# A change to a kernel

A Trainium2 kernel in raw Bass. Each change is traced through the code before it is run; then its result is given, and at the end why.

## The inputs

From the reference program:

~~~python
kernel_name = 'mk_gnn_preln_d4_gnn_r32_be0a08'
~~~

The reference program's inputs, by name, type and shape:

~~~text
x: float32 [3125, 128]
src: int32 [103125]
dst: int32 [103125]
edge_attr_64: float32 [103125, 64]
edge_type_16: int32 [103125]
edge_weight1: float32 [103125, 1]
node_type_8: int32 [3125]
node_vec1: float32 [3125, 1]
L0_gnn_msg_W1: float32 [256, 128]
L0_gnn_msg_b1: float32 [128]
L0_gnn_msg_W2: float32 [128, 128]
L0_gnn_msg_b2: float32 [128]
L0_gnn_upd_W1: float32 [256, 128]
L0_gnn_upd_b1: float32 [128]
L0_gnn_upd_W2: float32 [128, 128]
L0_gnn_upd_b2: float32 [128]
L0_gnn_att_W1: float32 [256, 128]
L0_gnn_att_b1: float32 [128]
L0_gnn_att_W2: float32 [128, 1]
L0_gnn_att_b2: float32 [1]
L0_gnn_glb_W: float32 [128, 128]
L0_gnn_glb_b: float32 [128]
L1_gnn_eps: float32 []
L1_gnn_W1: float32 [128, 128]
L1_gnn_b1: float32 [128]
L1_gnn_gamma: float32 [128]
L1_gnn_beta: float32 [128]
L1_gnn_W2: float32 [128, 128]
L1_gnn_b2: float32 [128]
L2_gnn_type_emb: float32 [8, 128]
L2_gnn_Wk: float32 [256, 128]
L2_gnn_Wq: float32 [256, 128]
L2_gnn_Wv: float32 [256, 128]
L2_gnn_rel_scale: float32 [16, 8]
L2_gnn_Wo: float32 [128, 128]
L2_gnn_bo: float32 [128]
L2_gnn_Wskip: float32 [256, 128]
L2_gnn_gamma: float32 [128]
L2_gnn_beta: float32 [128]
L3_gnn_Wq: float32 [128, 128]
L3_gnn_bq: float32 [128]
L3_gnn_Wk: float32 [128, 128]
L3_gnn_bk: float32 [128]
L3_gnn_Wv: float32 [128, 128]
L3_gnn_bv: float32 [128]
L3_gnn_We: float32 [64, 8]
L3_gnn_be: float32 [8]
L3_gnn_Wc1: float32 [1, 32]
L3_gnn_bc1: float32 [32]
L3_gnn_Wc2: float32 [32, 8]
L3_gnn_bc2: float32 [8]
L3_gnn_Wd1: float32 [1, 16]
L3_gnn_bd1: float32 [16]
L3_gnn_Wd2: float32 [16, 8]
L3_gnn_bd2: float32 [8]
L3_gnn_Wo: float32 [128, 128]
L3_gnn_bo: float32 [128]
L3_gnn_gamma: float32 [128]
L3_gnn_beta: float32 [128]
~~~

## The kernel

This version passes the check below. Parts that the changes do not touch are left out, as marked.

~~~python
import numpy as np
import concourse.bass as bass
from concourse import mybir
from contextlib import ExitStack
f32 = mybir.dt.float32
i32 = mybir.dt.int32
bf16 = mybir.dt.bfloat16
ALU = mybir.AluOpType
ACT = mybir.ActivationFunctionType
AX = mybir.AxisListType
P = 128
N = 3125
E = 103125
F = 128
NB = -(-N // P)
NP = NB * P
H = 8
DH = F // H
NC = -(-E // P)
TAIL = E - (NC - 1) * P
NV = -(-((E + NB * (P - 1)) // P) // 16) * 16
ROWS = NV * P
PADHI = 30
ds = bass.ds
# ... lines 25 to 27 left out
        self.nc, self.ctx, self.sems = nc, ctx, []
# ... lines 29 to 35 left out
    def sb(self, name, shape, dt=f32):
        return self.ctx.enter_context(self.nc.sbuf_tensor(name, shape, dt))
    def sem(self, name):
        self.sems.append(self.nc.alloc_semaphore(name=name))
        return self.sems[-1]
    def psum(self, name, shape):
        return self.ctx.enter_context(self.nc.psum_tensor(name, shape, f32))
    def dram(self, name, shape, dt=f32):
        return self.nc.dram_tensor(name, shape, dt, kind="Internal").ap()
def constants(nc, top):
    k = {}
    k["ones"] = top.sb("ones", [P, P])
# ... lines 48 to 51 left out
    k["ident"] = top.sb("ident", [P, P])
    k["tri"] = top.sb("tri", [P, P])
    k["before"] = top.sb("before", [P, P])
    k["iota"] = top.sb("iota", [P, P])
    k["iota_bf"] = top.sb("iota_bf", [P, P], bf16)
    k["part"] = top.sb("part", [P, 1])
# ... lines 58 to 60 left out
        block = ctx.enter_context(nc.Block())
# ... lines 62 to 83 left out
def load_keys(nc, k, key_in, key_col, lo_col, key_row, lo_row, ps, tag):
    NT = -(-NC // P)
# ... lines 86 to 88 left out
        rows = c.sb("key_rows" + tag, [P, NT, P])
# ... lines 90 to 95 left out
        turned = c.sem("keys_turned" + tag)
        stored = c.sem("keys_stored" + tag)
        block = ctx.enter_context(nc.Block())
# ... lines 99 to 124 left out
        def _(pe):
            pe.wait_ge(cast, 4)
            for t in range(NT):
                nc.tensor.transpose(ps[:, t, 0:P], rows[:, t, :], k["ident"][:, :]).then_inc(turned, 1)
                nc.tensor.transpose(ps[:, t, P:2 * P], lo_f[:, t, :], k["ident"][:, :]).then_inc(turned, 1)
W_REC = 2 + 3 * H
# ... lines 131 to 143 left out
        self.nc, self.k, self.a, self.feat, self.ps = nc, k, a, feat, ps
# ... lines 145 to 152 left out
        self.bias = c.sb("term_bias", [P, 3, H])
        self.zeroed, self.weights = c.sem("zeroed"), c.sem("term_weights")
        self.arrived = [c.sem(f"attr_in{j}") for j in range(2)]
        self.rows_in = [c.sem(f"term_rows_in{j}") for j in range(2)]
        self.types_in = [c.sem(f"term_types_in{j}") for j in range(2)]
        self.hots, self.hidden = c.sem("type_hots"), c.sem("dist_hidden")
        self.turned, self.moved = c.sem("attr_turned"), c.sem("attr_moved")
        self.done, self.kept = c.sem("terms_done"), c.sem("terms_kept")
        self.admitted, self.let = c.sem("loads_admitted"), c.sem("turns_admitted")
# ... lines 162 to 171 left out
    def load(self, sp, i, j, whole=True):
        G, n = self.G, self.G * P if whole else self.TAIL_EDGES
        at = (i * (2 * G) + j * G) * P
# ... lines 175 to 194 left out
        nc.vector.tensor_scalar(self.type_of[:, :], self.k["part"][:, :], float(-self.TYPE0), None, ALU.add).then_inc(self.zeroed, 1)
# ... lines 196 to 205 left out
        at = i * (2 * self.G) + j * self.G
# ... lines 207 to 219 left out
        product = self.nc.tensor.transpose(self.ps[0:ATTR, 6 + j, q * P:(q + 1) * P], self.raw[:, j, q, :], self.k["ident"][:, :])
# ... lines 221 to 239 left out
        at = slice(self.HID0, self.HID1)
# ... lines 241 to 246 left out
def sort_edges(nc, k, key_col, lo_col, fields, rec, chunk_block, ps, scratch, tag, a=None, feat=None):
# ... lines 248 to 264 left out
            hots = s.sem("hots" + tag)
# ... lines 266 to 281 left out
                        nc.vector.tensor_tensor(onehot_lo[:, j, :, :], k["iota"][:, None, :].to_broadcast([P, GC, P]),
                                                lo_col[:, ds(at, GC)].rearrange("p (c o) -> p c o", o=1).to_broadcast([P, GC, P]),
                                                ALU.is_equal)
                        nc.vector.tensor_tensor(onehot_hi[:, j, :, :], k["iota"][:, None, 0:NB].to_broadcast([P, GC, NB]),
                                                hi_col[:, ds(at, GC)].rearrange("p (c o) -> p c o", o=1).to_broadcast([P, GC, NB]),
                                                ALU.is_equal).then_inc(hots, 1)
# ... lines 288 to 303 left out
            tot = s.sb("tot" + tag, [P, NB], i32)
            chunks = s.sb("chunks" + tag, [P, NB])
            upto = s.sb("upto" + tag, [P, NB])
            first = s.sb("first" + tag, [P, NB])
# ... lines 308 to 314 left out
            def _(pool):
                nc.gpsimd.iota(iota_v[:, :], [[1, NV]], base=0, channel_multiplier=0,
                               allow_small_or_imprecise_dtypes=True).then_inc(made, 1)
# ... lines 318 to 327 left out
                nc.vector.tensor_tensor_scan(upto[:, :], k["ones"][:, 0:NB], chunks[:, :], 0.0, ALU.mult, ALU.add).then_inc(step, 1)
# ... lines 329 to 342 left out
                nc.tensor.matmul(ps[:, 1, 0:NB], k["ones"][:, :], hist[:, :], start=True, stop=True).then_inc(step, 1)
                nc.tensor.matmul(ps[:, 2, 0:NB], k["tri"][:, :], hist[:, :], start=True, stop=True).then_inc(step, 1)
                pe.wait_ge(step, 9)
                nc.tensor.transpose(ps[0:NB, 3, 0:P], first[:, :], k["ident"][:, :]).then_inc(step, 1)
                pe.wait_ge(step, 12)
                for j in range(2):
                    last = nc.tensor.matmul(ps[0:1, 4 + j, 0:NV // 2], k["ones"][0:NB, 0:1],
                                            reached[:, j * (NV // 2):(j + 1) * (NV // 2)], start=True, stop=True)
# ... lines 351 to 373 left out
            placed = s.sem("placed" + tag)
            chain = s.sem("chain" + tag)
            packed = s.sem("packed" + tag)
            admitted = s.sem("admitted" + tag)
# ... lines 378 to 410 left out
                    nc.vector.tensor_tensor(hot_lo[:, j, 0:n, :], k["iota"][:, None, :].to_broadcast([P, n, P]),
                                            lo_col[:, ds(at, n)].rearrange("p (c o) -> p c o", o=1).to_broadcast([P, n, P]), ALU.is_equal)
                    nc.vector.tensor_tensor(hot_hi[:, j, 0:n, :], k["iota"][:, None, 0:NB].to_broadcast([P, n, NB]),
                                            hi_col[:, ds(at, n)].rearrange("p (c o) -> p c o", o=1).to_broadcast([P, n, NB]), ALU.is_equal)
                    nc.vector.tensor_scalar(hot_lo_t[:, j, 0:n, :], lrow[:, j, 0:n, :], k["part"][:, 0:1], None, ALU.is_equal).then_inc(hots, 1)
                    for g in range(n):
                        last = nc.vector.scalar_tensor_tensor(junk[:, j, g, 0:P], krow[:, j, g, :], key_col[:, ds(at + g, 1)], k["before"][:, :],
                                                              ALU.is_equal, ALU.mult, accum_out=inside[:, j, g:g + 1])
# ... lines 419 to 423 left out
                        last = nc.vector.scalar_tensor_tensor(junk[:, j, g, P:P + NB], k["iota"][:, 0:NB], hi_col[:, ds(at + g, 1)], ps[:, 2 + (j * G + g) % 4, 0:NB],
                                                              ALU.is_equal, ALU.mult, accum_out=base[:, j, g:g + 1])
# ... lines 426 to 470 left out
                nc.tensor.matmul(ps[:, 0, 0:NB], k["ident"][:, :], start[:, :], start=True, stop=True,
                                 skip_group_check=True).then_inc(counted, 1)
# ... lines 473 to 541 left out
def sorted_index(nc, k, rec, src_i, loc, loc_row, ps, tag):
    NT = -(-NV // P)
# ... lines 544 to 550 left out
        turned = c.sem("loc_turned" + tag)
        moved = c.sem("loc_moved" + tag)
        stored = c.sem("loc_stored" + tag)
        block = ctx.enter_context(nc.Block())
# ... lines 555 to 572 left out
        def _(pe):
            pe.wait_ge(split, 1)
            for t in range(NT):
                w = min(P, NV - t * P)
                nc.tensor.transpose(ps[0:w, t, 0:P], loc[:, t * P:t * P + w], k["ident"][:, :]).then_inc(turned, 1)
# ... lines 578 to 586 left out
    def col(name, src, n=P):
# ... lines 588 to 616 left out
    w["kv_h"] = top.sb("w_kv_h", [P, 2 * F])
    w["kv_t"] = top.sb("w_kv_t", [P, 2 * F])
# ... lines 619 to 642 left out
        block = ctx.enter_context(nc.Block())
        @block.sync
        def _(sp):
            for dst, src in jobs:
                sp.dma_start(dst, src).then_inc(loaded, 16)
            sp.wait_ge(loaded, 16 * len(jobs))
    return w
def wide(ps):
    return ps[:, :, :].rearrange("p b n -> p (b n)")
# ... lines 652 to 657 left out
        zeroed, loaded, turned = c.sem("x_zeroed"), c.sem("x_loaded"), c.sem("x_turned")
        block = ctx.enter_context(nc.Block())
        @block.sync
        def _(sp):
            sp.dma_start(raw[:, 0:NB - 1, :], x_in[0:(NB - 1) * P, :].rearrange("(t p) f -> p t f", p=P)).then_inc(loaded, 16)
            sp.wait_ge(zeroed, 1)
            sp.dma_start(raw[0:LAST, NB - 1, :], x_in[(NB - 1) * P:N, :]).then_inc(loaded, 16)
        @block.tensor
        def _(pe):
            pe.wait_ge(loaded, 32)
            for t in range(NB):
                last = nc.tensor.transpose(wide(ps)[:, t * P:(t + 1) * P], raw[:, t, :], k["ident"][:, :])
            last.then_inc(turned, 1)
        @block.vector
        def _(dve):
            nc.vector.memset(raw[:, NB - 1, :], 0.0).then_inc(zeroed, 1)
            dve.wait_ge(turned, 1)
            nc.vector.tensor_copy(xt[:, :], wide(ps)[:, 0:NP])
# ... lines 676 to 741 left out
        def _(sp):
            if dram is not None:
                sp.wait_ge(kept, NB)
                sp.dma_start(dram.rearrange("(t p) f -> p t f", p=P), dest[:, :, 0:width]).then_inc(stored, 16)
                sp.wait_ge(stored, 16)
# ... lines 747 to 749 left out
def load_blocks(nc, chunk_block, at, n, most):
    return nc.values_load_multi_w_load_instructions(chunk_block[0:1, ds(at, n)], engines=[mybir.EngineType.PE],
                                                    min_val=0, max_val=most, skip_runtime_bounds_check_because=
                                                    "sort_edges counts the node blocks begun: 1 to NB, less one")[1]
# ... lines 754 to 757 left out
def attention_messages(nc, k, w, g, table, here, ps, tag):
    with ExitStack() as ctx:
# ... lines 760 to 863 left out
        def _(pe):
# ... lines 865 to 882 left out
            def half_step(now, before):
                if now is not None:
                    blocks = load_blocks(nc, g["block"], now[0] * CH + now[1] * U, U, NB - 1)
                    pe.wait_ge(hots, now[0] * 2 + (now[1] + 3))
# ... lines 887 to 899 left out
def collect(nc, k, ps, acc_t, sums, n_sums, tag, scale=None):
    with ExitStack() as ctx:
        c = Core(nc, ctx)
        rows = c.sb("acc_rows" + tag, [P, NP])
        out, ready, turned = c.sem("acc_out" + tag), c.sem("acc_ready" + tag), c.sem("acc_turned" + tag)
        block = ctx.enter_context(nc.Block())
        @block.vector
        def _(dve):
            if n_sums:
                nc.vector.tensor_copy(sums[:, :], wide(ps)[:, NP:NP + n_sums]).then_inc(out, 1)
            else:
                dve.sem_inc(out, 1)
            nc.vector.tensor_copy(rows[:, :], wide(ps)[:, 0:NP]).then_inc(out, 1)
            if scale is not None:
                dve.wait_ge(out, 2)
                scale(dve, rows, out)
            dve.wait_ge(turned, 1)
# ... lines 917 to 923 stand in the diff
def global_vector(nc, k, w, ht, glob, ps):
    with ExitStack() as ctx:
        c = Core(nc, ctx)
        mean = c.sb("node_mean", [P, 1])
        meaned, scaled, ready = c.sem("meaned"), c.sem("mean_scaled"), c.sem("glob_ready")
        block = ctx.enter_context(nc.Block())
        @block.vector
        def _(dve):
            nc.vector.tensor_reduce(mean[:, :], ht[:, 0:N], AX.X, ALU.add).then_inc(meaned, 1)
            dve.wait_ge(meaned, 1)
            nc.vector.tensor_scalar(mean[:, :], mean[:, :], 1.0 / N, None, ALU.mult).then_inc(scaled, 1)
        @block.tensor
        def _(pe):
            pe.wait_ge(scaled, 1)
            nc.tensor.matmul(ps[:, 0, 0:1], w["glb_w"][:, :], mean[:, :], start=True, stop=True).then_inc(ready, 1)
        @block.scalar
        def _(act):
            act.wait_ge(ready, 1)
            nc.scalar.activation(glob[:, :], ps[:, 0, 0:1], ACT.Relu, bias=w["glb_b"][:, 0:1])
def update_nodes(nc, k, w, ht, acc_t, sums, glob, ps, tag):
    with ExitStack() as ctx:
        c = Core(nc, ctx)
        bias = c.sb("msg_bias" + tag, [P, NB, F])
# ... lines 947 to 952 left out
        def _(dve):
            nc.vector.tensor_tensor(bias[:, :, :], w["msg_b2"][:, None, :].to_broadcast([P, NB, F]),
                                    sums[:, 0:NB].rearrange("p (t o) -> p t o", o=1).to_broadcast([P, NB, F]), ALU.mult).then_inc(biased, 1)
# ... lines 956 to 980 left out
        def _(act):
            act.wait_ge(hid_made, 1)
            nc.scalar.activation(hid[:, :], wide(ps)[:, 0:NP], ACT.Relu, bias=w["upd_b1"][:, 0:1]).then_inc(hid_kept, 1)
def add_into(nc, xt, terms, tag):
    with ExitStack() as ctx:
        c = Core(nc, ctx)
        added = c.sem("x_added" + tag)
        block = ctx.enter_context(nc.Block())
        @block.vector
        def _(dve):
            for n, term in enumerate(terms):
                if n:
                    dve.wait_ge(added, n)
                nc.vector.tensor_tensor(xt[:, :], xt[:, :], term, ALU.add).then_inc(added, 1)
STEPS0 = 2
def layer0(nc, k, w, g, table, xt, ps):
    with ExitStack() as ctx:
        c = Core(nc, ctx)
        ht = c.sb("ht0", [P, NP])
# ... lines 1000 to 1002 left out
        for step in range(STEPS0):
            tag = f"0{step}"
            with ExitStack() as rctx:
                r = Core(nc, rctx)
                here = r.sb("here" + tag, [P, NB, 2 * F])
# ... lines 1008 to 1010 left out
            with ExitStack() as rctx:
                r = Core(nc, rctx)
                acc_t = r.sb("acc_t" + tag, [P, NP])
                sums = r.sb("att_sums" + tag, [P, NB])
# ... lines 1015 to 1125 left out
def edge_products(nc, k, g, table, wide_row, here, width, got, spool, ps, tag, terms=None):
    with ExitStack() as ctx:
# ... lines 1128 to 1141 left out
        CH = 2 * U
        PR = U // 2
# ... lines 1144 to 1183 left out
        def _(dve):
# ... lines 1185 to 1192 left out
            def combine(i, j):
                at = i * CH + j * U
                def heads(m):
                    dve.wait_ge(multiplied, i * (2 * PR) + (2 * PR + j * PR + m + 1))
                    nc.vector.tensor_reduce(got[:, ds(at + 2 * m, 2), 0, :], prod[:, j, 2 * m:2 * m + 2, :].rearrange("p q (h d) -> p q h d", h=H),
                                            AX.X, ALU.add).then_inc(summed, 1)
                for m in range(PR):
# ... lines 1200 to 1205 left out
                    nc.vector.tensor_tensor(prod[:, j, 2 * m:2 * m + 2, :], there[:, j, 2 * m:2 * m + 2, 0:F], bank[:, :, 0:F],
                                            ALU.mult).then_inc(multiplied, 1)
# ... lines 1208 to 1210 left out
                nc.vector.tensor_copy(idx[:, j, :], g["src"][:, ds(at + CH, U)]).then_inc(indexed, 1)
# ... lines 1212 to 1221 left out
        def _(pe):
            pe.sem_inc(spread, 2 * PR)
            def target_rows(i, j):
                blocks = load_blocks(nc, g["block"], i * CH + j * U, U, NB - 1)
                pe.wait_ge(hots, i * 2 + (j + 3))
                for m in range(PR):
                    pe.wait_ge(multiplied, i * (2 * PR) + (2 * PR + j * PR + m))
                    for q in (2 * m, 2 * m + 1):
                        last = nc.tensor.matmul(ps[:, WORK, (q % 2) * width:(q % 2 + 1) * width], hot_t[:, j, q * P:(q + 1) * P],
                                                here[:, :, :].rearrange("p t f -> p (t f)")[:, ds(blocks[q] * width, width)],
                                                start=True, stop=True, skip_group_check=True)
                    last.then_inc(spread, 1)
# ... lines 1234 to 1324 stand in the diff
        c = Core(nc, ctx)
        kind = c.sb("node_kind", [T, NP], i32)
        hot = c.sb("node_kind_hot", [T, NP])
        padded, loaded, hotted, made = c.sem("kind_padded"), c.sem("kind_loaded"), c.sem("kind_hot"), c.sem("tet_made")
        block = ctx.enter_context(nc.Block())
        @block.sync
        def _(sp):
            sp.wait_ge(padded, 1)
            sp.dma_start(kind[:, 0:N], kinds.rearrange("(o n) -> o n", o=1).to_broadcast([T, N])).then_inc(loaded, 16)
        @block.vector
        def _(dve):
            nc.vector.memset(kind[:, :], -1).then_inc(padded, 1)
            dve.wait_ge(loaded, 16)
            nc.vector.tensor_scalar(hot[:, :], kind[:, :], k["part"][0:T, 0:1], None, ALU.is_equal).then_inc(hotted, 1)
# ... lines 1339 to 1341 left out
        def _(pe):
            pe.wait_ge(hotted, 1)
            for a, b in SPANS:
                last = nc.tensor.matmul(wide(ps)[:, a:b], w["type_emb"][:, :], hot[:, a:b], start=True, stop=True)
            last.then_inc(made, 1)
# ... lines 1347 to 1352 left out
        def _(pe):
            for a, b in SPANS:
                for n, (wt, xt) in enumerate(parts):
                    last = nc.tensor.matmul(wide(ps)[:, a:b], wt, xt[:, a:b], start=n == 0, stop=n == len(parts) - 1)
            last.then_inc(made, 1)
# ... lines 1358 to 1364 left out
def elu_into(nc, xt, y, low, gamma, beta):
    with ExitStack() as ctx:
# ... lines 1367 to 1370 left out
        def _(dve):
            nc.vector.tensor_scalar(y[:, :], y[:, :], gamma, beta, ALU.mult, ALU.add).then_inc(step, 1)
            dve.wait_ge(step, 1)
            nc.vector.tensor_scalar(low[:, :], y[:, :], 0.0, None, ALU.min).then_inc(step, 1)
            nc.vector.scalar_tensor_tensor(xt[:, :], y[:, :], 0.0, xt[:, :], ALU.max, ALU.add).then_inc(step, 1)
            dve.wait_ge(done, 1)
            dve.wait_ge(step, 3)
            nc.vector.scalar_tensor_tensor(xt[:, :], low[:, :], -1.0, xt[:, :], ALU.add, ALU.add)
        @block.scalar
# ... lines 1380 to 1417 stand in the diff
        elu_into(nc, xt, ht, acc_t, w["l2_gamma"][:, 0:1], w["l2_beta"][:, 0:1])
SEGS = P // H
SEGC = NV // SEGS
SEGE = SEGC * P
BIG = 1.5e38
def segment_rows(nc, k, g, got, row, same, gid_row, gid8, ps):
    with ExitStack() as ctx:
        c = Core(nc, ctx)
        blk = c.sb("blk_f", [1, NV])
# ... lines 1427 to 1430 left out
        ready, spread, ids, turned, kept = c.sem("blk_ready"), c.sem("blk_spread"), c.sem("ids_ready"), c.sem("seg_turned"), c.sem("seg_kept")
        before_set = c.sem("before_set")
        shifted, masks, firsts = c.sem("shifted"), c.sem("masks_made"), c.sem("firsts")
        block = ctx.enter_context(nc.Block())
        @block.gpsimd
        def _(pool):
            nc.gpsimd.iota(inner[:, :], [[1, 1]], base=0, channel_multiplier=1).then_inc(masks, 1)
        @block.vector
        def _(dve):
            nc.vector.tensor_copy(blk[:, :], g["block"][:, :]).then_inc(ready, 1)
            dve.wait_ge(spread, 1)
            for n in range(2):
                half = slice(n * (NV // 2), (n + 1) * (NV // 2))
                nc.vector.scalar_tensor_tensor(gid[:, half], ps[:, n, 0:NV // 2], float(P), g["loc"][:, half], ALU.mult, ALU.add).then_inc(ids, 1)
            dve.wait_ge(ids, 2)
            nc.vector.tensor_copy(gid8[:, :].rearrange("p (c h s) -> p c h s", h=H, s=SEGS),
                                  gid[:, :].rearrange("p (s c) -> p c s", s=SEGS)[:, :, None, :].to_broadcast([P, SEGC, H, SEGS])).then_inc(ids, 1)
# ... lines 1448 to 1461 left out
        def _(sp):
            sp.wait_ge(kept, SEGC)
            sp.wait_ge(before_set, 1)
            sp.dma_start(before[1:P, :], gid_row[0:P - 1, SEGE - 1:SEGE]).then_inc(shifted, 16)
        @block.scalar
        def _(act):
            nc.scalar.activation(before[:, :], k["ones"][:, 0:1], ACT.Copy).then_inc(before_set, 1)
# ... lines 1469 to 1481 left out
def carried(nc, k, carry, local, over, ps, tag, reverse, most):
    with ExitStack() as ctx:
# ... lines 1484 to 1487 left out
        turned, step, back = c.sem("carry_turned" + tag), c.sem("carry_steps" + tag), c.sem("carry_back" + tag)
# ... lines 1489 to 1523 left out
            def _(sp):
                sp.wait_ge(zeroed, 1)
                sp.dma_start(nxt[0:P - 1, :], same[1:P, 0:1]).then_inc(moved, 16)
                sp.wait_ge(moved, 16)
# ... lines 1528 to 1561 left out
            def _(dve):
                nc.vector.tensor_tensor_scan(whole_row(gate), whole_row(gate), k["zeros"][:, 0:1].to_broadcast([P, SEGE]), carry[:, 0:1], ALU.mult, ALU.add).then_inc(step, 1)
                dve.wait_ge(step, 1)
                nc.vector.tensor_tensor(out[:, :], out[:, :], gate[:, :], ALU.add)
# ... lines 1566 to 1577 left out
        def _(dve):
            nc.vector.tensor_tensor(row[:, :], row[:, :], tmp[:, :], ALU.subtract).then_inc(centred, 1)
        @block.scalar
        def _(act):
            act.wait_ge(centred, 1)
            nc.scalar.activation(row[:, :], row[:, :], ACT.Exp)
# ... lines 1584 to 1588 left out
        def _(dve):
            nc.vector.reciprocal(tmp[:, :], tmp[:, :]).then_inc(inverted, 1)
            dve.wait_ge(inverted, 1)
            nc.vector.tensor_tensor(row[:, :], row[:, :], tmp[:, :], ALU.mult)
# ... lines 1593 to 1600 left out
        def _(pe):
            for t in range(SEGC):
                if t >= 8:
                    pe.wait_ge(kept, t - 7)
                nc.tensor.transpose(ps[:, t % 8, 0:P], row[:, t * P:(t + 1) * P], k["ident"][:, :]).then_inc(turned, 1)
        @block.vector
        def _(dve):
            for t in range(SEGC):
                dve.wait_ge(turned, t + 1)
                nc.vector.tensor_copy(dest[:, t, :, :], ps[:, t % 8, 0:P].rearrange("p (h s) -> p h s", h=H)).then_inc(kept, 1)
# ... lines 1611 to 1667 left out
        def _(sp):
            for n in range(4):
                if n >= 2:
                    sp.wait_ge(a3, n - 1)
                sp.dma_start(term[:, n % 2, :, :], records[:, n * SQ:(n + 1) * SQ, 2:2 + 2 * H]).then_inc(term_in[n % 2], 16)
# ... lines 1673 to 1693 left out
        def _(sp):
            sp.wait_ge(padded, 1)
            sp.dma_start(row[:, 0:N], vec.rearrange("n o -> o n")).then_inc(loaded, 16)
        @block.vector
        def _(dve):
            nc.vector.memset(row[:, :], 0.0).then_inc(padded, 1)
            dve.wait_ge(out, 1)
            nc.vector.tensor_tensor(here[:, :, F:F + H], ps[:, 7, 0:NB * H].rearrange("p (t h) -> p t h", h=H),
                                    w["bc2"][:, None, :].to_broadcast([P, NB, H]), ALU.add).then_inc(biased, 1)
# ... lines 1703 to 1713 left out
        def _(act):
            act.wait_ge(made, 1)
            nc.scalar.activation(hid[:, :], wide(ps)[0:HIDC, 0:NP], ACT.Relu, bias=w["bc1"][:, 0:1]).then_inc(kept, 1)
            act.wait_ge(biased, 1)
            nc.scalar.activation(here[:, :, F:F + H], here[:, :, F:F + H], ACT.Sigmoid)
# ... lines 1719 to 1724 left out
        def _(dve):
            nc.vector.tensor_copy(sums[:, :], wide(ps)[0:3 * H, 0:NP])
# ... lines 1727 to 1740 left out
        def _(pe):
            for a, b in SPANS:
                last = nc.tensor.matmul(wide(ps)[:, a:b], spread[:, :], sums[:, a:b], start=True, stop=True)
            last.then_inc(made, 1)
        @block.vector
        def _(dve):
            dve.wait_ge(made, 1)
            nc.vector.tensor_tensor(acc_t[:, :], v_t[:, :], wide(ps)[:, 0:NP], ALU.mult)
# ... lines 1749 to 1763 left out
        def _(pe):
            pe.wait_ge(step, 2)
            for t in range(NB):
                last = nc.tensor.transpose(wide(ps)[:, t * P:(t + 1) * P], xt[:, t * P:(t + 1) * P], k["ident"][:, :])
            last.then_inc(turned, 1)
# ... lines 1769 to 1774 left out
def layer3(nc, k, w, g, rec, table, xt, vec, out, ps):
    with ExitStack() as ctx:
        c = Core(nc, ctx)
        ht = c.sb("ht3", [P, NP])
        layernorm(nc, k, xt, ht, ps, "3")
        with ExitStack() as ectx:
            got = Core(nc, ectx).sb("got3", [P, NV, H])
            with ExitStack() as gctx:
                pairs = Core(nc, gctx).sb("pairs3", [P, NV, 2, H])
                with ExitStack() as rctx:
                    here = Core(nc, rctx).sb("here3", [P, NB, F + H])
# ... lines 1786 to 1790 left out
            with ExitStack() as rctx:
                r = Core(nc, rctx)
                row = r.sb("score_rows", [P, SEGE])
# ... lines 1794 to 1801 left out
        with ExitStack() as rctx:
            r = Core(nc, rctx)
            v_t = r.sb("v_t", [P, NP])
            sums = r.sb("sums3", [3 * H, NP])
            spread = r.sb("spread3", [3 * H, F])
# ... lines 1807 to 1834 left out
        def _(dve):
            for g in indices:
                nc.vector.memset(g["src"][:, NV:NV + 2 * U], 0)
def build(nc, a, out):
    Core.spent.clear()
    with ExitStack() as ctx:
        top = Core(nc, ctx)
        ps = top.psum("ps", [P, 8, 512])
        k = constants(nc, top)
        rec = top.dram("rec", [P * (NV + 1), W_REC])
        rec_s = top.dram("rec_s", [P * (NV + 1), 2])
        by_dst, by_src = {}, {}
# ... lines 1847 to 1854 left out
        with ExitStack() as sctx:
# ... lines 1856 to 1859 left out
            load_keys(nc, k, a["src"], feat[:, 0:NC, 0], feat_s[:, 0:NC, 1], *rows_s, ps, "s")
            load_keys(nc, k, a["dst"], feat_s[:, 0:NC, 0], feat[:, 0:NC, 1], *rows_d, ps, "d")
            sort_edges(nc, k, feat[:, 0:NC, 0], feat_s[:, 0:NC, 1], lambda c, n: feat_s[:, ds(c, n), :], rec_s, by_src["block"], ps, rows_s, "s",
                       a, feat)
            sort_edges(nc, k, feat_s[:, 0:NC, 0], feat[:, 0:NC, 1], lambda c, n: feat[:, ds(c, n), :], rec, by_dst["block"], ps, rows_d, "d")
        clear_index(nc, [by_dst, by_src])
        sorted_index(nc, k, rec, by_dst["src"][:, 0:NV], by_dst["loc"], by_dst["loc_row"], ps, "id")
        sorted_index(nc, k, rec_s, by_src["src"][:, 0:NV], by_src["loc"], by_src["loc_row"], ps, "is")
        w = load_weights(nc, top, a)
        xt = top.sb("xt", [P, NP])
# ... lines 1870 to 1879 stand in the diff
    from concourse.bass_utils import run_bass_kernel_spmd
    nc = bacc.Bacc("TRN2", target_bir_lowering=False, num_devices=1)
    arrays, a = {}, {}
    for name, value in inputs.items():
        v = np.asarray(value)
        if name in ("L1_gnn_W1", "L1_gnn_W2"):
            v = v.T
        if v.ndim == 0:
            v = v.reshape(1)
        v = np.ascontiguousarray(v)
# ... lines 1890 to 1895 left out
~~~

## The check

Each version is built for the chip and then run in the instruction-level simulator with its race detector on. The run must end, and the outputs must be finite and agree with the reference within bounds. A version can fail by a data race, a semaphore race, a deadlock, NaN or inf, wrong values, a read of memory that it has not written, or a refusal by the build. The simulator fills memory that was never written with NaN and refuses most reads of bytes that still belong to an earlier tile.

## Change 1, to the kernel above

~~~diff
--- before.py
+++ after.py
@@ -917,7 +917,7 @@
             nc.vector.tensor_copy(acc_t[:, :], wide(ps)[:, 0:NP])
         @block.tensor
         def _(pe):
-            pe.wait_ge(out, 5 if scale is not None else 2)
+            pe.wait_ge(out, 7 if scale is not None else 2)
             for t in range(NB):
                 last = nc.tensor.transpose(wide(ps)[:, t * P:(t + 1) * P], rows[:, t * P:(t + 1) * P], k["ident"][:, :])
             last.then_inc(turned, 1)
@@ -1234,91 +1234,228 @@
             with pe.Fori(0, ITERS) as i:
                 for j in range(2):
                     target_rows(i, j)
-def hgt_weights(nc, k, g, got, ex, ps):
-    with ExitStack() as ctx:
-        c = Core(nc, ctx)
+FAR = 1e30
+def hgt_pass(nc, k, g, table, here, rec, low, ps):
+    tag = "2"
+    GROUPS = 2 * ITERS
+    with ExitStack() as ctx:
+        c = Core(nc, ctx)
+        idx = c.sb("idx" + tag, [P, 2, U], i32)
+        there = c.sb("there" + tag, [P, 2, U, 2 * F])
+        rows = c.sb("locrows" + tag, [P, 2, U * P], bf16)
+        hot_t = c.sb("hot_t" + tag, [P, 2, U * P])
+        hot_s = c.sb("hot_s" + tag, [P, 2, U, P])
+        prod = c.sb("prod" + tag, [P, 2, U, F])
+        msg = c.sb("msg" + tag, [P, 2, U, F])
+        dots = c.sb("dots" + tag, [P, 2, U, H])
+        rel = c.sb("rel" + tag, [P, 2, U, H])
+        ex = c.sb("ex" + tag, [P, 2, U, H])
         empty = c.sb("empty", [P, NV])
-        top1 = c.sb("top1", [P, 1])
-        row = c.sb("top_row", [1, P])
-        used, step, turned = c.sem("rel_used"), c.sem("hgt_steps"), c.sem("top_turned")
-        spread = c.sem("top_spread")
-        block = ctx.enter_context(nc.Block())
-        @block.vector
-        def _(dve):
-            nc.vector.tensor_scalar(empty[:, :], g["loc"][:, :], 0.0, -1e30, ALU.is_lt, ALU.mult).then_inc(step, 1)
-            nc.vector.scalar_tensor_tensor(ex[:, :, :], got[:, :, 0, :], float(DH) ** -0.5, ex[:, :, :], ALU.mult, ALU.mult).then_inc(used, 1)
-            dve.wait_ge(step, 1)
-            dve.wait_ge(used, 1)
-            nc.vector.tensor_tensor(ex[:, :, :], ex[:, :, :], empty[:, :].rearrange("p (v o) -> p v o", o=1).to_broadcast([P, NV, H]), ALU.add).then_inc(step, 1)
-            dve.wait_ge(step, 2)
-            nc.vector.tensor_reduce(top1[:, :], ex[:, :, :], AX.XY, ALU.max).then_inc(step, 1)
-            dve.wait_ge(turned, 1)
-            nc.vector.tensor_reduce(row[:, 0:1], ps[0:1, 0, 0:P], AX.X, ALU.max).then_inc(step, 1)
-            dve.wait_ge(spread, 1)
-            nc.vector.tensor_scalar(top1[:, :], ps[:, 1, 0:1], -1.0, None, ALU.mult).then_inc(step, 1)
-        @block.tensor
-        def _(pe):
-            pe.wait_ge(step, 3)
-            nc.tensor.transpose(ps[0:1, 0, 0:P], top1[:, :], k["ident"][:, :]).then_inc(turned, 1)
-            pe.wait_ge(step, 4)
-            nc.tensor.matmul(ps[:, 1, 0:1], k["ones"][0:1, :], row[:, 0:1], start=True, stop=True).then_inc(spread, 1)
-        @block.scalar
-        def _(act):
-            act.wait_ge(step, 5)
-            nc.scalar.activation(ex[:, :, :], ex[:, :, :], ACT.Exp, bias=top1[:, 0:1])
-def hgt_messages(nc, k, g, ex, spool, ps):
-    tag = "2m"
-    with ExitStack() as ctx:
-        c = Core(nc, ctx)
-        val = c.sb("val" + tag, [P, 2, U, F])
-        msg = c.sb("msg" + tag, [P, 2, U, F])
-        hot = c.sb("hot" + tag, [P, 2, U, P])
-        val_in = [c.sem(f"val_in{j}" + tag) for j in range(2)]
-        mass = c.sb("mass" + tag, [P, 2, U, H])
-        multiplied, placed, added = c.sem("multiplied" + tag), c.sem("placed" + tag), c.sem("added" + tag)
+        most = c.sb("group_most" + tag, [P, 2])
+        found = c.sb("found_most" + tag, [P, 2])
+        shift = c.sb("shift" + tag, [P, 2])
+        fade = c.sb("fade" + tag, [P, 2])
+        begun = c.sb("begun_row" + tag, [1, GROUPS])
+        begun_all = c.sb("begun_all" + tag, [P, GROUPS])
+        passed = c.sb("passed" + tag, [P, GROUPS, NB])
+        indexed, admitted, hots, spread = c.sem("indexed" + tag), c.sem("adm" + tag), c.sem("hots" + tag), c.sem("spread" + tag)
+        multiplied, summed = c.sem("multiplied" + tag), c.sem("headed" + tag)
+        scaled, masked, topped, turned = c.sem("rel_scaled" + tag), c.sem("masked" + tag), c.sem("topped" + tag), c.sem("most_turned" + tag)
+        reduced, shifted, faded, weighed = c.sem("most_reduced" + tag), c.sem("shifted" + tag), c.sem("faded" + tag), c.sem("weighed" + tag)
+        rescaled, placed, added, lowered = c.sem("rescaled" + tag), c.sem("msg_placed" + tag), c.sem("added" + tag), c.sem("lowered" + tag)
+        prepared, starts = c.sem("prepared" + tag), c.sem("starts_spread" + tag)
+        gathered = [[c.sem(f"gat{j}{q}" + tag) for q in range(U)] for j in range(2)]
+        rows_in = [c.sem(f"rin{j}" + tag) for j in range(2)]
+        rel_in = [c.sem(f"rel_in{j}" + tag) for j in range(2)]
         block = ctx.enter_context(nc.Block())
         CH = 2 * U
+        PR = U // 2
+        records = rec.rearrange("(p v) w -> p v w", p=P)[:, :, 2 + 2 * H:2 + 3 * H]
+        TURN = 2 * F
         @block.sync
         def _(sp):
             with sp.Fori(0, ITERS) as i:
                 for j in range(2):
-                    sp.wait_ge(multiplied, i * 2 + (j + 1))
-                    sp.dma_start(val[:, j, :, :], spool[:, ds(i * CH + j * U, U), :]).then_inc(val_in[j], 16)
-        @block.vector
-        def _(dve):
-            dve.sem_inc(multiplied, 2)
-            with dve.Fori(0, ITERS) as i:
+                    sp.wait_ge(hots, i * 2 + (j + 1))
+                    sp.dma_start(rows[:, j, :], g["loc_row"][ds((i * CH + j * U) * P, U * P)].rearrange("(o n) -> o n", o=1)
+                                 .to_broadcast([P, U * P])).then_inc(rows_in[j], 16)
+                    sp.wait_ge(scaled, i * 2 + (j + 1))
+                    sp.dma_start(rel[:, j, :, :], records[:, ds(i * CH + j * U, U), :]).then_inc(rel_in[j], 16)
+            for j in range(2):
+                sp.wait_ge(rel_in[j], 16 * ITERS)
+        @block.gpsimd
+        def _(pool):
+            with pool.Fori(0, ITERS) as i:
                 for j in range(2):
-                    at = i * CH + j * U
-                    dve.wait_ge(added, i * 2 + (j + 1))
+                    pool.wait_ge(indexed, i * 2 + (j + 1))
+                    pool.wait_ge(placed, i * 2 + (j + 1))
+                    pool.sem_inc(admitted, 1)
                     for q in range(U):
-                        nc.vector.tensor_scalar(hot[:, j, q, :], k["iota"][:, :], g["loc"][:, ds(at + q, 1)], None, ALU.is_equal)
-                    dve.wait_ge(val_in[j], i * 16 + 16)
-                    nc.vector.tensor_tensor(msg[:, j, :, :].rearrange("p q (h d) -> p (q h) d", h=H), val[:, j, :, :].rearrange("p q (h d) -> p (q h) d", h=H),
-                                            ex[:, ds(at, U), :].rearrange("p q (h o) -> p (q h) o", o=1).to_broadcast([P, U * H, DH]),
-                                            ALU.mult).then_inc(multiplied, 1)
+                        nc.gpsimd.indirect_dma_start(there[:, j, q, :], None, table,
+                                                     bass.IndirectOffsetOnAxis(idx[:, j, q:q + 1], 0)).then_inc(gathered[j][q], 16)
+        @block.vector
+        def _(dve):
+            dve.sem_inc(hots, 2)
+            dve.sem_inc(scaled, 2)
+            dve.sem_inc(placed, 2)
+            dve.sem_inc(multiplied, 1)
+            for j in range(2):
+                nc.vector.tensor_copy(idx[:, j, :], g["src"][:, j * U:(j + 1) * U]).then_inc(indexed, 1)
+            nc.vector.memset(shift[:, :], FAR).then_inc(prepared, 1)
+            nc.vector.memset(low[:, :], FAR).then_inc(prepared, 1)
+            nc.vector.tensor_scalar(empty[:, :], g["loc"][:, :], 0.0, -FAR, ALU.is_lt, ALU.mult).then_inc(prepared, 1)
+            nc.vector.tensor_copy(begun[:, :], g["block"][:, :].rearrange("o (n u) -> o n u", u=U)[:, :, 0]).then_inc(prepared, 1)
+            dve.wait_ge(starts, 1)
+            nc.vector.tensor_copy(begun_all[:, :], ps[:, WORK, 0:GROUPS]).then_inc(prepared, 1)
+            dve.wait_ge(prepared, 5)
+            nc.vector.tensor_tensor(passed[:, :, :], k["iota"][:, None, 0:NB].to_broadcast([P, GROUPS, NB]),
+                                    begun_all[:, :].rearrange("p (n o) -> p n o", o=1).to_broadcast([P, GROUPS, NB]), ALU.is_lt).then_inc(prepared, 1)
+            dve.wait_ge(prepared, 6)
+            nc.vector.tensor_scalar(passed[:, :, :], passed[:, :, :], 2 * FAR, FAR, ALU.mult, ALU.subtract).then_inc(prepared, 1)
+            dve.wait_ge(prepared, 7)
+            def targets(i, j):
+                dve.wait_ge(rows_in[j], i * 16 + 16)
+                dve.wait_ge(spread, i * (2 * PR) + (j * PR - PR))
+                nc.vector.tensor_scalar(hot_t[:, j, :], rows[:, j, :], k["part"][:, 0:1], None, ALU.is_equal).then_inc(hots, 1)
+            def first_targets(j):
+                dve.wait_ge(rows_in[j], 16)
+                nc.vector.tensor_scalar(hot_t[:, j, :], rows[:, j, :], k["part"][:, 0:1], None, ALU.is_equal).then_inc(hots, 1)
+            def logits(i, j, again):
+                at = i * CH + j * U
+                if again:
+                    dve.wait_ge(added, i * 2 + (j - 1))
+                nc.vector.tensor_tensor(hot_s[:, j, :, :], k["iota"][:, None, :].to_broadcast([P, U, P]),
+                                        g["loc"][:, ds(at, U)].rearrange("p (c o) -> p c o", o=1).to_broadcast([P, U, P]), ALU.is_equal)
+                def heads(m):
+                    dve.wait_ge(multiplied, i * (2 * PR) + (j * PR + m + 2))
+                    nc.vector.tensor_reduce(dots[:, j, 2 * m:2 * m + 2, :], prod[:, j, 2 * m:2 * m + 2, :].rearrange("p q (h d) -> p q h d", h=H),
+                                            AX.X, ALU.add).then_inc(summed, 1)
+                for m in range(PR):
+                    for q in (2 * m, 2 * m + 1):
+                        dve.wait_ge(gathered[j][q], i * 16 + 16)
+                    dve.wait_ge(spread, i * (2 * PR) + (j * PR + m + 1))
+                    nc.vector.tensor_tensor(prod[:, j, 2 * m:2 * m + 2, :], there[:, j, 2 * m:2 * m + 2, 0:F],
+                                            ps[:, WORK, 0:2 * F].rearrange("p (q f) -> p q f", q=2), ALU.mult).then_inc(multiplied, 1)
+                    if m:
+                        heads(m - 1)
+                heads(PR - 1)
+                nc.vector.tensor_copy(idx[:, j, :], g["src"][:, ds(at + CH, U)]).then_inc(indexed, 1)
+                dve.wait_ge(rel_in[j], i * 16 + 16)
+                dve.wait_ge(summed, i * (2 * PR) + (j * PR + PR))
+                nc.vector.scalar_tensor_tensor(dots[:, j, :, :], dots[:, j, :, :], float(DH) ** -0.5, rel[:, j, :, :], ALU.mult, ALU.mult).then_inc(scaled, 1)
+                dve.wait_ge(scaled, i * 2 + (j + 3))
+                nc.vector.tensor_tensor(dots[:, j, :, :], dots[:, j, :, :], empty[:, ds(at, U)].rearrange("p (v o) -> p v o", o=1).to_broadcast([P, U, H]),
+                                        ALU.add).then_inc(masked, 1)
+                dve.wait_ge(masked, i * 2 + (j + 1))
+                nc.vector.tensor_reduce(most[:, j:j + 1], dots[:, j, :, :], AX.XY, ALU.max).then_inc(topped, 1)
+            def running(i, j):
+                dve.wait_ge(turned, i * 2 + (j + 1))
+                nc.vector.tensor_reduce(found[:, j:j + 1], ps[:, WORK, TURN:TURN + P], AX.X, ALU.max).then_inc(reduced, 1)
+                dve.wait_ge(reduced, i * 2 + (j + 1))
+                dve.wait_ge(weighed, i * 2 + j)
+                nc.vector.scalar_tensor_tensor(shift[:, j:j + 1], found[:, j:j + 1], -1.0, shift[:, 1 - j:2 - j], ALU.mult, ALU.min).then_inc(shifted, 1)
+                dve.wait_ge(shifted, i * 2 + (j + 1))
+                nc.vector.scalar_tensor_tensor(low[:, :], passed[:, ds(i * 2 + j, 1), :].rearrange("p o t -> p (o t)"), shift[:, j:j + 1], low[:, :],
+                                               ALU.max, ALU.min).then_inc(lowered, 1)
+            def values(i, j):
+                now = nc.values_load_multi_w_load_instructions(g["block"][0:1, ds(i * CH + j * U, 1)], engines=[mybir.EngineType.DVE],
+                                                               min_val=0, max_val=NB - 1, skip_runtime_bounds_check_because=
+                                                               "sort_edges counts the node blocks begun: 1 to NB, less one")[1]
+                dve.wait_ge(faded, i * 2 + (j + 1))
+                dve.wait_ge(added, i * 2 + j)
+                acc = wide(ps)[:, ds(now[0] * F, F)]
+                tot = wide(ps)[:, ds(now[0] * H + NP, H)]
+                nc.vector.tensor_scalar(acc, acc, fade[:, j:j + 1], None, ALU.mult)
+                nc.vector.tensor_scalar(tot, tot, fade[:, j:j + 1], None, ALU.mult).then_inc(rescaled, 1)
+                dve.wait_ge(weighed, i * 2 + (j + 1))
+                nc.vector.tensor_tensor(msg[:, j, :, :].rearrange("p q (h d) -> p (q h) d", h=H),
+                                        there[:, j, :, F:2 * F].rearrange("p q (h d) -> p q h d", h=H),
+                                        ex[:, j, :, :].rearrange("p q (h o) -> p q h o", o=1).to_broadcast([P, U, H, DH]), ALU.mult).then_inc(placed, 1)
+            def group(i, j, again, ahead):
+                logits(i, j, again)
+                if ahead is not None:
+                    targets(*ahead)
+                running(i, j)
+                values(i, j)
+            first_targets(0)
+            logits(0, 0, False)
+            first_targets(1)
+            running(0, 0)
+            values(0, 0)
+            group(0, 1, False, (1, 0))
+            with dve.Fori(1, ITERS - 1) as i:
+                group(i, 0, True, (i, 1))
+                group(i, 1, True, (i + 1, 0))
+            group(ITERS - 1, 0, True, (ITERS - 1, 1))
+            group(ITERS - 1, 1, True, None)
         @block.scalar
         def _(act):
-            with act.Fori(0, ITERS) as i:
+            def step(i, j, again):
+                act.wait_ge(shifted, i * 2 + (j + 1))
+                if again:
+                    act.wait_ge(added, i * 2 + (j - 1))
+                nc.scalar.activation(ex[:, j, :, :], dots[:, j, :, :], ACT.Exp, bias=shift[:, j:j + 1])
+                nc.scalar.activation(fade[:, j:j + 1], shift[:, 1 - j:2 - j], ACT.Exp, bias=shift[:, j:j + 1], scale=-1.0).then_inc(faded, 1)
+                act.sem_inc(weighed, 1)
+            for j in range(2):
+                step(0, j, False)
+            with act.Fori(1, ITERS) as i:
                 for j in range(2):
-                    act.wait_ge(added, i * 2 + (j + 1))
-                    nc.scalar.activation(mass[:, j, :, :], ex[:, ds(i * CH + j * U, U), :], ACT.Copy).then_inc(placed, 1)
-        @block.tensor
-        def _(pe):
-            pe.sem_inc(added, 2)
+                    step(i, j, True)
+        @block.tensor
+        def _(pe):
             zero_accumulators(nc, k, ps)
-            with pe.Fori(0, ITERS) as i:
-                for j in range(2):
-                    at = i * CH + j * U
-                    blocks = load_blocks(nc, g["block"], at, U, NB - 1)
-                    pe.wait_ge(placed, i * 2 + (j + 1))
-                    pe.wait_ge(multiplied, i * 2 + (j + 3))
-                    for q in range(U):
-                        nc.tensor.matmul(wide(ps)[:, ds(blocks[q] * F, F)], hot[:, j, q, :], msg[:, j, q, :],
-                                         start=False, stop=True, skip_group_check=True)
-                        last = nc.tensor.matmul(wide(ps)[:, ds(blocks[q] * H + NP, H)], hot[:, j, q, :], mass[:, j, q, :],
-                                                start=False, stop=True, skip_group_check=True)
-                    last.then_inc(added, 1)
+            pe.wait_ge(prepared, 4)
+            nc.tensor.matmul(ps[:, WORK, 0:GROUPS], k["ones"][0:1, :], begun[:, :], start=True, stop=True).then_inc(starts, 1)
+            pe.wait_ge(prepared, 5)
+            def target_pairs(i, j, blocks, pairs):
+                pe.wait_ge(hots, i * 2 + (j + 3))
+                for m in pairs:
+                    pe.wait_ge(multiplied, i * (2 * PR) + (j * PR + m + 1))
+                    for q in (2 * m, 2 * m + 1):
+                        last = nc.tensor.matmul(ps[:, WORK, (q % 2) * F:(q % 2 + 1) * F], hot_t[:, j, q * P:(q + 1) * P],
+                                                here[:, :, :].rearrange("p t f -> p (t f)")[:, ds(blocks[q] * F, F)],
+                                                start=True, stop=True, skip_group_check=True)
+                    last.then_inc(spread, 1)
+            def turn(i, j):
+                pe.wait_ge(topped, i * 2 + (j + 1))
+                nc.tensor.matmul(ps[:, WORK, TURN:TURN + P], most[:, j:j + 1].to_broadcast([P, P]), k["ident"][:, :],
+                                 start=True, stop=True, skip_group_check=True).then_inc(turned, 1)
+            def add(i, j, blocks):
+                pe.wait_ge(rescaled, i * 2 + (j + 1))
+                pe.wait_ge(placed, i * 2 + (j + 3))
+                for q in range(U):
+                    nc.tensor.matmul(wide(ps)[:, ds(blocks[q] * F, F)], hot_s[:, j, q, :], msg[:, j, q, :],
+                                     start=False, stop=True, skip_group_check=True)
+                    last = nc.tensor.matmul(wide(ps)[:, ds(blocks[q] * H + NP, H)], hot_s[:, j, q, :], ex[:, j, q, :],
+                                            start=False, stop=True, skip_group_check=True)
+                last.then_inc(added, 1)
+            def group(i, j, ahead):
+                blocks = load_blocks(nc, g["block"], i * CH + j * U, U, NB - 1)
+                target_pairs(i, j, blocks, range(1, PR))
+                turn(i, j)
+                if ahead is not None:
+                    first = load_blocks(nc, g["block"], ahead[0] * CH + ahead[1] * U, 2, NB - 1)
+                    target_pairs(*ahead, first, range(1))
+                add(i, j, blocks)
+            target_pairs(0, 0, load_blocks(nc, g["block"], 0, 2, NB - 1), range(1))
+            group(0, 0, (0, 1))
+            with pe.Fori(0, ITERS - 1) as i:
+                group(i, 1, (i + 1, 0))
+                group(i + 1, 0, (i + 1, 1))
+            group(ITERS - 1, 1, None)
+    with ExitStack() as ctx:
+        c = Core(nc, ctx)
+        lowest, ready = c.sem("lowest"), c.sem("factors_ready")
+        last_low = c.sb("last_low", [P, 1])
+        block = ctx.enter_context(nc.Block())
+        @block.vector
+        def _(dve):
+            nc.vector.tensor_reduce(last_low[:, :], low[:, :], AX.X, ALU.min).then_inc(lowest, 1)
+        @block.scalar
+        def _(act):
+            act.wait_ge(lowest, 1)
+            nc.scalar.activation(low[:, :], low[:, :], ACT.Exp, bias=last_low[:, 0:1], scale=-1.0)
 def type_rows(nc, k, w, kinds, tet, ps):
     T = 8
     with ExitStack() as ctx:
@@ -1380,38 +1517,37 @@
         def _(act):
             act.wait_ge(step, 2)
             nc.scalar.activation(low[:, :], low[:, :], ACT.Exp).then_inc(done, 1)
-def layer2(nc, k, w, g, rec, table, spool, xt, kinds, ps):
+def layer2(nc, k, w, g, rec, table, xt, kinds, ps):
     with ExitStack() as ctx:
         c = Core(nc, ctx)
         ht = c.sb("ht2", [P, NP])
         tet = c.sb("tet", [P, NP])
         layernorm(nc, k, xt, ht, ps, "2")
         type_rows(nc, k, w, kinds, tet, ps)
-        with ExitStack() as ectx:
-            e = Core(nc, ectx)
-            ex = e.sb("ex", [P, NV, H])
-            with ExitStack() as gctx:
-                got = Core(nc, gctx).sb("got2", [P, NV, 1, H])
-                with ExitStack() as rctx:
-                    rows = Core(nc, rctx).sb("rows2", [P, NB, 2 * F])
-                    node_rows(nc, k, [(ht, w["kv_h"][:, :]), (tet, w["kv_t"][:, :])], 2 * F, None, rows, ps, "2kv", dram=table)
-                with ExitStack() as rctx:
-                    here = Core(nc, rctx).sb("here2", [P, NB, F])
-                    node_rows(nc, k, [(ht, w["Wq_h"][:, :]), (tet, w["Wq_t"][:, :])], F, None, here, ps, "2q")
-                    records = rec.rearrange("(p v) w -> p v w", p=P)
-                    edge_products(nc, k, g, table, 2 * F, here, F, got, spool, ps, "2",
-                                  terms=(ex, records[:, :, 2 + 2 * H:2 + 3 * H]))
-                hgt_weights(nc, k, g, got, ex, ps)
-            hgt_messages(nc, k, g, ex, spool, ps)
+        low = c.sb("low2", [P, NB])
+        with ExitStack() as rctx:
+            rows = Core(nc, rctx).sb("rows2", [P, NB, 2 * F])
+            node_rows(nc, k, [(ht, w["kv_h"][:, :]), (tet, w["kv_t"][:, :])], 2 * F, None, rows, ps, "2kv", dram=table)
+        with ExitStack() as rctx:
+            here = Core(nc, rctx).sb("here2", [P, NB, F])
+            node_rows(nc, k, [(ht, w["Wq_h"][:, :]), (tet, w["Wq_t"][:, :])], F, None, here, ps, "2q")
+            hgt_pass(nc, k, g, table, here, rec, low, ps)
         acc_t = c.sb("acc_t2", [P, NP])
         sums = c.sb("sums2", [P, NB * H])
+        inv = c.sb("inv2", [P, NB * H])
         def normalise(dve, rows, out):
-            nc.vector.tensor_scalar(sums[:, :], sums[:, :], 1e-16, None, ALU.add).then_inc(out, 1)
+            factor = low[:, :].rearrange("p (t o) -> p t o", o=1).to_broadcast([P, NB, H])
+            per_head = sums[:, :].rearrange("p (t h) -> p t h", h=H)
+            nc.vector.tensor_tensor(per_head, per_head, factor, ALU.mult).then_inc(out, 1)
             dve.wait_ge(out, 3)
-            nc.vector.reciprocal(sums[:, :], sums[:, :]).then_inc(out, 1)
+            nc.vector.tensor_scalar(inv[:, :], sums[:, :], 1e-16, None, ALU.add).then_inc(out, 1)
             dve.wait_ge(out, 4)
+            nc.vector.reciprocal(inv[:, :], inv[:, :]).then_inc(out, 1)
+            dve.wait_ge(out, 5)
+            nc.vector.tensor_tensor(inv[:, :].rearrange("p (t h) -> p t h", h=H), inv[:, :].rearrange("p (t h) -> p t h", h=H), factor, ALU.mult).then_inc(out, 1)
+            dve.wait_ge(out, 6)
             heads = rows[:, :].rearrange("p (g d) -> p g d", d=DH)
-            nc.vector.tensor_tensor(heads, heads, sums[:, :].rearrange("p (g o) -> p g o", o=1).to_broadcast([P, NB * H, DH]), ALU.mult).then_inc(out, 1)
+            nc.vector.tensor_tensor(heads, heads, inv[:, :].rearrange("p (g o) -> p g o", o=1).to_broadcast([P, NB * H, DH]), ALU.mult).then_inc(out, 1)
         collect(nc, k, ps, acc_t, sums, NB * H, "2", scale=normalise)
         project(nc, k, [(w["l2_Wo"][:, :], acc_t), (w["Wskip_h"][:, :], ht), (w["Wskip_t"][:, :], tet)], w["l2_bo"][:, 0:1], None, acc_t, ps, "2")
         layernorm(nc, k, acc_t, ht, ps, "2b", relu=False)
@@ -1870,10 +2006,9 @@
         load_nodes(nc, k, a["x"], xt, ps)
         table2 = top.dram("table_wide", [NP, 2 * F])
         table1 = top.dram("table_narrow", [NP, F])
-        spool = top.dram("value_spool", [P, NV, F])
         layer0(nc, k, w, by_dst, table2, xt, ps)
         layer1(nc, k, w, by_src, table1, xt, ps)
-        layer2(nc, k, w, by_dst, rec, table2, spool, xt, a["node_type_8"], ps)
+        layer2(nc, k, w, by_dst, rec, table2, xt, a["node_type_8"], ps)
         layer3(nc, k, w, by_dst, rec, table1, xt, a["node_vec1"], out, ps)
 def kernel(**inputs):
     import concourse.bacc as bacc
~~~

### Trace

1. Hunks in order.
 - `collect`: `pe.wait_ge(out, 5 ...)` becomes 7 when `scale` is given.
 - `hgt_weights` and `hgt_messages` go. `hgt_pass` arrives, with new SBUF tiles, semaphores, an online softmax with DVE rescale of the accumulators in `wide(ps)`, and bank `WORK` at columns 0:256 and `TURN` 256:384.
 - `layer2`: `got`, `ex` and the spool go; `low`, `inv` and a longer `normalise` come.
 - `build`: `spool` goes.

2. Constants. NB=25 and NP=3200. E+25*127=106300 gives 830 chunks, rounded to NV=832. The accumulators end at 3200+200=3400, inside bank 6 (3072..3583). The definition of `WORK` is left out; a separate bank 7 is what the layout leaves. `U` and `ITERS` are left out too. With U=8, GROUPS=104 would fit the 512 columns of `ps[:, WORK, 0:GROUPS]`.

3. `out` in `collect`: the sums copy gives 1 and the rows copy 2. `normalise` adds five: factor 3, eps 4, reciprocal 5, second factor 6, rows 7. The DVE waits 2, 3, 4, 5, 6 match, and PE waits 7. Any other caller with `scale` would sit in lines left out; no printed line shows one.

4. Preparation. `prepared` counts shift 1, low 2, empty 3, begun 4. PE waits 4 and multiplies `ones[0:1,:]` by `begun`, K=1. DVE waits `starts`, copies to `begun_all` (5), then 6 and 7 with waits. PE waits 5 before it writes WORK again, so that bank is free of the copy.

5. Gather. Pool at (0,0) waits indexed 1, placed 1; at (0,1) 2, 2. At (1,0) it waits indexed 3, given by the copy in `logits(0,0)`, and placed 3, given by `values(0,0)` over the initial 2. So `there[0]` is refilled only after its message is made. The last copy reads `src` columns up to NV+2U, which `clear_index` sets. This closes.

6. Rows and rel. SP for (1,0) waits hots 3, met by `first_targets(0)`, then scaled 3, met in `logits(0,0)`. `targets(1,0)` waits spread 2*PR-PR=PR, all pairs of (0,0), before `hot_t[0]` is overwritten. At the last trip `ahead` is None and SP waits `rel_in` in full. Does the SP order hang? For (i,1) it needs hots 2i+2 and scaled 2i+2, both from round i-1, so no cycle.

7. WORK pairs. The first pair waits multiplied 1, the initial `sem_inc`. Pair m of (i,j) waits 2*PR*i+PR*j+m+1, meaning every earlier pair has been read. DVE waits spread one above. These alternate strictly, also in the middle trips where PE handles (i,1) then (i+1,0).

8. ACT. `act.sem_inc(weighed, 1)` is a sequencer instruction, and the Trainium skill's PSUM page says such an increment is no completion signal. Does `msg` read `ex` too early? `values` first waits `faded`, attached to the second activation, and the ScalarE queue is strict FIFO; `ex` was activated before it. The overwrite of `shift[j]` against the previous `fade` read is likewise covered by the earlier `faded` wait. `ex[j]` reuse waits `added` 2i+j-1, the add of (i-1,j). All of these close on `faded` and `added`.

9. Mathematics. `shift` is minus the running maximum; `fade`=exp(shift_now-shift_before), 0 at first because of FAR. Only the first block of a group can hold earlier sums, and that is what DVE rescales. `passed` is FAR for blocks below `begun`, else -FAR, so `low[t]` keeps the shift of the last group touching t. The final factor exp(last_low-low) is at most 1, and `normalise` applies it to sum and numerator. Values hold.

10. Accumulator order. `values(i,j)` waits added 2i+j (all earlier adds) before scaling `acc` and `tot`; PE waits rescaled 2i+j+1 and placed 2i+j+3. DVE writes leave the has_written bits as TensorE left them, so the adds accumulate, provided `zero_accumulators` (body left out) set them. WORK is another bank, so pair writes do not touch these.

11. `low` is read and rewritten each group with no wait on `lowered`. Later DVE instructions of the same group increment `rescaled` and `placed`, and the next group waits on `multiplied`, set by still later DVE work. An earlier write has drained by then.

12. Shapes. In `values` the output `msg` is viewed as [P, U*H, DH], while both inputs are [P, U, H, DH]. Element counts and order agree, so the stream is right. Whether the builder insists on equal shapes is not shown; this leaves a chance of a refusal.

13. The turned maximum. PE runs `turn(i,j)`, writing WORK 256:384, then immediately `target_pairs(*ahead, first, range(1))`, writing WORK 0:256. DVE reads `ps[:, WORK, TURN:TURN + P]` in `running`, after `turned`. What holds the next pair back until that read ends? First trip: `target_pairs(0,1)` waits hots 0+(1+3)=4, met by `first_targets(1)`, which DVE issues before `running(0,0)`. It waits multiplied PR+1, met by the initial 1 plus the PR products of (0,0), all done before `topped`. Neither depends on `reduced`.

14. A middle trip, (i,0) with ahead (i,1): hots 2i+4 is met by `targets(i,1)`, placed before `running(i,0)` inside `group`; multiplied 2*PR*i+PR+1 is met already. So the pair matmul and the `tensor_reduce` are released together, on all 128 partitions of one bank. Columns are disjoint, but the skill's PSUM page says a TensorE write and a VectorE read of one bank and quadrant collide even at disjoint columns, and must be guarded by bank. PE never waits on `reduced`, and `shifted` reaches it only through `rescaled`, in `add`, after the pair. The last trip has `ahead=None` and is free of it. The register loads between the two matmuls order nothing.

15. Weighing. Step 13's unguarded same-bank access recurs in every group but the last. It is a bank conflict unless the detector compares only bytes. Step 12 would come earlier if the builder refuses unequal shapes, which is uncertain. Semaphore counts and values hold. The forecast is a conflict in WORK between the reduction of `found` and the next group's first pair.

Verdict before the run: it fails with a data race (chance of passing: 36 in 100).

### Result

The version failed with a data race.

~~~text
PsumBankConflict: PSUM bank conflict (core 0): DVE READ(ps) and the earlier PE WRITE(ps) both use PSUM bank 7, partitions 0-31, and nothing orders them: the earlier instruction is PE instruction #12898 and engine DVE is only synchronized with PE instructions through #12897.
Prior Instruction I-8481 :  PE Matmult out=[dt.float32@ps_set+3584:[[4096, 128], [1, 128]]] in=[dt.float32@here2_set:R[PE_tmp_8479][[3200, 128], [1, 128]], dt.float32@hot_t2_set+1024:[[2048, 128], [1, 128]]] start_tensor_calc=True stop_tensor_calc=True tile_size=(128, 128) tile_position=(0, 0) 
Current Instruction I-7882 : DVE TensorReduce wait:S[most_turned2]>=1 out=[dt.float32@found_most2_set:[[2, 128], [1, 1]]] in=[dt.float32@ps_set+3840:[[4096, 128], [1, 128]]] op=AluOpType.max axis=AxisListType.X  update:S[most_reduced2]++1
~~~

## Trying a fix

Steps 13 and 14 found this fault. The message's PE write at `ps_set+3584` is a pair matmul of `here2` by `hot_t2`; its DVE read at `ps_set+3840` is the `found` reduction, which waits only `most_turned2` 1. A repair can hold the ahead pair on `reduced`.

~~~diff
--- before.py
+++ after.py
@@ -1437,4 +1437,5 @@
                 if ahead is not None:
                     first = load_blocks(nc, g["block"], ahead[0] * CH + ahead[1] * U, 2, NB - 1)
+                    pe.wait_ge(reduced, i * 2 + (j + 1))
                     target_pairs(*ahead, first, range(1))
                 add(i, j, blocks)
~~~

`reduced` reaches 2i+j+1 when the reduction in `running(i, j)` completes, so the next pair starts after that read of bank 7. That reduction needs `turned`, already issued, and `targets`, whose `spread` count covers older pairs only, so no cycle arises. The one call serves the prologue and the loop. The remaining risk is a second fault behind the first, such as the sequencer increment of `weighed` or the accumulator rescale; the waits on `faded`, `added` and `rescaled` appear to cover these. Chance of passing: 84 in 100.

The patched version passed the check.

The pass confirms that waiting for `reduced` orders the reduction and the ahead pair, and that the added wait closes no cycle; the patched version was not run on a chip. The patch cures the fault. It gives up only the overlap of the next group's first pair with the `found` reduction, and leaves the rest of the change in place.

## Why change 1 failed

The deciding rule goes by PSUM bank and 32-partition quadrant, not by address; it stands on the Trainium skill's PSUM page.

Before the change, `hgt_weights` kept the turned maximum safe twice: its transpose wrote bank 0 and its spreading matmul bank 1, and PE waited for `step` 4, which follows the VectorE reduction, before that matmul. In `edge_products`, `multiplied` alternated the pairs with their reads.

A chip could be harmed, though not run: that page gives `PSUM_COLLISION`, status 1004 and wrong data for a VectorE read beside a TensorE write, if the two overlap in time.

The trace in hindsight. Step 13 decided it, and holds: for the first trip it recounted the `hots` and `multiplied` waits and found neither tied to `reduced`. Step 14 carried this to middle trips and excluded the last, whose `ahead` is None. The result settles the doubt of step 12: the build accepted `msg` viewed as [P, U*H, DH] against [P, U, H, DH] inputs. It also confirms the guess of step 2 that `WORK` is bank 7, and the assumed U=8, by the row length 2048 of `hot_t2`. Step 7 misstates one count: DVE waits for `spread` at the same number, 2*PR*i+PR*j+m+1, that the pair waits for in `multiplied`, not one above it; the alternation it describes holds. Step 10 still rests on the unprinted body of `zero_accumulators`; the patched version's pass supports it in the simulator only. Step 8 named no second fault, since `faded` already covered `ex`, and the patched version passed with that increment as it stood.

To carry over. When two engines use one PSUM bank in the same 32-partition quadrant, check that waits order each access of one against those of the other, not merely that the columns differ. Here PE's write ahead had to come after VectorE's read.
